# A change to a kernel

A Trainium2 kernel in raw Bass. Each change is traced through the code before it is run; then its result is given, and at the end why.

## The inputs

The reference program's inputs, by name, type and shape:

~~~text
x: float32 [4, 256, 256]
itok_BxS_13_99985: int32 [4, 256]
ctx_2048: float32 [4, 256, 256]
L0_attn_Wq: float32 [256, 256]
L0_attn_Wk: float32 [256, 256]
L0_attn_Wv: float32 [256, 256]
L0_attn_Wo: float32 [256, 256]
L0_attn_Wg1: float32 [256, 16]
L0_attn_Wg2: float32 [16, 256]
L0_attn_norm_weight: float32 [256]
L0_ffn_conv_w: float32 [256, 2]
L0_ffn_Wq: float32 [256, 128]
L0_ffn_Wk: float32 [256, 128]
L0_ffn_Wv: float32 [256, 256]
L0_ffn_Wg: float32 [256, 256]
L0_ffn_router_w: float32 [16, 16, 2]
L0_ffn_Wout: float32 [256, 256]
~~~

## The kernel

This version passes the check below. Parts that the changes do not touch are left out, as marked.

~~~python
from contextlib import ExitStack
import numpy as np
import concourse.bass as bass
from concourse import mybir
ALU = mybir.AluOpType
ACT = mybir.ActivationFunctionType
AX = mybir.AxisListType
F32 = mybir.dt.float32
I32 = mybir.dt.int32
P = 128
B, S, D = 4, 256, 256
TILES = B * S // P
KT = D // P
H, HD = 16, 16
HK = 8
L = B
E = 4
VOCAB = 12500
PER_EXPERT = VOCAB // E
LN_EPS, RMS_EPS = 1e-5, 1e-6
C_IDENT = 0
C_CAUSAL = C_IDENT + P
C_ROPE = C_CAUSAL + P
C_DECAY = C_ROPE + 2 * 2 * HD
C_PARITY = C_DECAY + 2 * H
C_CHUNK = C_PARITY + 2
C_ROPE2 = C_CHUNK + KT
C_TRIL = C_ROPE2 + L * 2 * HK
C_POW = C_TRIL + L * L * H
C_SLOT = C_POW + 1
C_END = C_SLOT + P
SLOTS = 7
ITEMS = [(0, 2), (2, 4), (4, 6), (6, 7)]
GROUPS = [(0, 0, 2), (0, 2, 4), (1, 0, 2), (1, 2, 3), (1, 3, 4)]
LATE = len(GROUPS) - 2
# ... lines 36 to 43 left out
    def rope(positions, dim):
        half = dim // 2
        theta = (np.float32(10000.0) ** (-2.0 * np.arange(half, dtype=np.float32) / np.float32(dim))).astype(np.float32)
        ang = (positions.astype(np.float32)[:, None] * theta[None, :]).astype(np.float64)
        cos, sin = np.cos(ang), np.sin(ang)
        return np.stack([np.concatenate([cos, cos], -1), np.concatenate([-sin, sin], -1)], 1)
# ... lines 50 to 60 left out
def decoder_block(nc, x, tokens, ctx, wq, wk, wv, wo, wg1, wg2, norm_w, conv_w, fwq, fwk, fwv, fwg, router, fwout,
                  consts, out):
    stack = ExitStack()
    with stack:
        def sb(name, shape, dt=F32):
            return stack.enter_context(nc.sbuf_tensor(name, shape, dt))
        bank = [stack.enter_context(nc.psum_tensor(f"bank{i}", [P, 512], F32)) for i in range(8)]
        made = {}
        def S_(name):
            if name not in made:
                made[name] = stack.enter_context(nc.semaphore(name))
            return made[name]
# ... lines 73 to 96 left out
        before = sb("before", [P, 2, E - 1, SLOTS])
# ... lines 98 to 141 left out
        xs_d = [nc.dram_tensor(f"xs_d{c}", (SLOTS * P, D), F32) for c in range(2)]
        ys_d = [nc.dram_tensor(f"ys_d{c}", (SLOTS * P, D), F32) for c in range(2)]
# ... lines 144 to 146 left out
        after = qx[:, :, :, :, :].rearrange("p b k h n -> p (b k h n)")
# ... lines 148 to 185 left out
        def rows(w):
            return w.rearrange("(k p) n -> p k n", p=P)
        def heads(ap, e=HD):
            return ap.rearrange("p (h e) -> p h e", e=e)
        def two(ap):
            return ap.rearrange("p (k n) -> p k n", k=KT)
        def x_bank(t):
            return t if t < 2 else 6 + t % 2
        def pool_pairs(l):
            return (l + 1) // 2
        def h2_bank(j):
            return 7 if j >= L and j % 2 else 2
        def keys_of(j):
            return sum(1 + (i % L < 3) + (i % L < 2) for i in range(j))
        def prev_of(j):
            return sum(2 * (i % L < L - 1) for i in range(j))
        def pair(l):
            return l * (l + 1) // 2
# ... lines 204 to 226 left out
            def fetch_experts(c, s0, s1):
                for s in range(s0, s1):
                    e = eng.value_load(slot_e[0:1, c, s:s + 1], min_val=0, max_val=E - 1)
                    eng.dma_start(slot_w[:, s, :, :], ctxT[:, bass.ds(e, 1), :, :].rearrange("p o k n -> p (o k) n"))\
                       .then_inc(S_(f"slot_w{c}{s}"), 16)
            def load_slots(c):
                eng.wait_ge(S_(f"scattered{c}"), 16 * L)
                if c:
                    eng.wait_ge(S_("xsT_made"), len(ITEMS))
                eng.dma_start(xs[:, :, :], xs_d[c][:, :].rearrange("(s q) d -> q s d", q=P)).then_inc(S_("xs_in"), 16)
            def store_slots(c, m):
                s0, s1 = ITEMS[m]
                n = len(ITEMS) * c + m
                eng.wait_ge(S_("ys_copied"), n + 1)
                eng.dma_start(ys_d[c][s0 * P:s1 * P, :].rearrange("(s q) d -> q s d", q=P),
                              ys[:, n % 2, 0:(s1 - s0) * D].rearrange("p (s d) -> p s d", d=D))\
                   .then_inc(S_(f"ys_stored{c}{m}"), 16)
# ... lines 244 to 259 left out
        def _(eng):
# ... lines 261 to 273 left out
            def sine_part(i):
                eng.wait_ge(S_("rope_tab"), 4 * (i // L + 1))
                if i >= 2:
                    eng.wait_ge(S_("roped"), i - 1)
                eng.wait_ge(S_("qk_silu"), i + 1)
                src = qk[:, i % 2, :].rearrange("p (h s d) -> p h s d", s=2, d=HD // 2)
                dst = rsin[:, i % 2, :].rearrange("p (h s d) -> p h s d", s=2, d=HD // 2)
                tab = rope_tab[:, i // L, 1, :].rearrange("p (h s d) -> p h s d", s=2, d=HD // 2)
                for s in range(2):
                    eng.tensor_tensor(dst[:, :, s, :], src[:, :, 1 - s, :], tab[:, :, s, :], ALU.mult)\
                       .then_inc(S_("sine"), 1)
            def scale_o(i):
                eng.wait_ge(S_("o_rstd"), i + 1)
                if i >= 2:
                    eng.wait_ge(S_("onT_made"), i - 1)
                eng.tensor_tensor(heads(on[:, i % 2, :]), heads(og[:, i % 2, :]),
                                  ors[:, i % 2, :].unsqueeze(2).to_broadcast([P, H, HD]), ALU.mult)\
                   .then_inc(S_("o_normed"), 1)
            def ln_rstd(n, i):
                eng.wait_ge(S_(f"ln{n}_stats"), i + 1)
                eng.tensor_scalar(rstd[:, n, i:i + 1], agg[:, n, i, 1:2], LN_EPS, None, ALU.add)\
                   .then_inc(S_(f"ln{n}_rstd"), 1)
                eng.wait_ge(S_(f"ln{n}_rstd"), 2 * i + 1)
                eng.tensor_tensor(rstd[:, n, i:i + 1], rstd[:, n, i:i + 1], half_neg, ALU.pow)\
                   .then_inc(S_(f"ln{n}_rstd"), 1)
# ... lines 299 to 317 left out
                    eng.wait_ge(S_("turned"), 4 * n + 3)
                    eng.tensor_tensor(dst[:, k, :], dst[:, k, :], wk_sin[:, k, :], ALU.add)\
                       .then_inc(S_("turned"), 1)
            def scatter(j):
                c, l = j // L, j % L
                if l == 0:
                    eng.wait_ge(S_("pos"), 1)
                    eng.wait_ge(S_("xs_zeroed"), 32)
                eng.wait_ge(S_("h1_done"), j + 1)
                eng.indirect_dma_start(xs_d[c][:, :], bass.IndirectOffsetOnAxis(ap=pos[:, l, c:c + 1], axis=0),
                                       h1[:, j, :], None).then_inc(S_(f"scattered{c}"), 16)
            def gather(j):
                c, l = j // L, j % L
                if l == 0:
                    for m in range(len(ITEMS)):
                        eng.wait_ge(S_(f"ys_stored{c}{m}"), 16)
                if c:
                    eng.wait_ge(S_("ln1_sum"), l + 1)
                eng.indirect_dma_start(yg[:, l, :], None, ys_d[c][:, :],
                                       bass.IndirectOffsetOnAxis(ap=pos[:, l, c:c + 1], axis=0))\
                   .then_inc(S_(f"y_back{j}"), 16)
            def attention_round(i):
                if i + 1 < TILES:
                    sine_part(i + 1)
                if 0 <= i - 2:
                    scale_o(i - 2)
                    ln_rstd(0, i - 2)
                if 0 <= i - 3:
                    scatter(i - 3)
                if 1 <= i < L:
                    turn_keys(i)
            def route_weights(g):
                c, l0, l1 = GROUPS[g]
                n = l1 - l0
                eng.wait_ge(S_("d_copied"), 4 * c + l1)
                eng.wait_ge(S_("tanh"), 4 * c + l1)
                eng.tensor_scalar(side[:, c, l0:l1, :], fd[:, c, l0:l1, :], 0.0, 0.5, ALU.is_ge, ALU.subtract)\
                   .then_inc(S_("side"), 1)
                eng.wait_ge(S_("side"), g + 1)
                if g:
                    eng.wait_ge(S_("weights"), g)
                sm = same[:, 0:n * l1 * H].rearrange("p (l m h) -> p l m h", l=n, m=l1)
                eng.tensor_tensor(sm, side[:, c, l0:l1, :].unsqueeze(2).to_broadcast([P, n, l1, H]),
                                  side[:, c, 0:l1, :].unsqueeze(1).to_broadcast([P, n, l1, H]), ALU.mult)\
                   .then_inc(S_("same"), 1)
                eng.tensor_tensor(pick[:, 0:n * H], th[:, c, l0:l1, :].rearrange("p l h -> p (l h)"),
                                  side[:, c, l0:l1, :].rearrange("p l h -> p (l h)"), ALU.mult)\
                   .then_inc(S_("pick"), 1)
                eng.wait_ge(S_("same"), 3 * g + 1)
                eng.tensor_scalar(same[:, 0:n * l1 * H], same[:, 0:n * l1 * H], 2.0, 0.5, ALU.mult, ALU.add)\
                   .then_inc(S_("same"), 1)
                eng.wait_ge(S_("pick"), 2 * g + 1)
                eng.tensor_scalar(pick[:, 0:n * H], pick[:, 0:n * H], 0.5, float(HK) ** -0.5, ALU.add, ALU.mult)\
                   .then_inc(S_("pick"), 1)
                eng.wait_ge(S_("same"), 3 * g + 2)
                eng.tensor_tensor(sm, sm, tril[:, l0:l1, 0:l1, :], ALU.mult).then_inc(S_("same"), 1)
            def weigh_values(g):
                c, l0, l1 = GROUPS[g]
                eng.wait_ge(S_("fv_copied"), L * c + l1)
                if c:
                    eng.wait_ge(S_("f_o"), 2)
                for l in range(max(l0, 1), l1):
                    eng.wait_ge(S_("amat"), L * c + l + 1)
                    a, n = pair(l), pool_pairs(l)
                    eng.tensor_tensor(fpv[:, a * D:(a + n) * D].rearrange("p (m e) -> p m e", e=HD),
                                      fv[:, c, 0:n, :].rearrange("p m (h e) -> p (m h) e", e=HD),
                                      amat[:, a * H:(a + n) * H].unsqueeze(2).to_broadcast([P, n * H, HD]), ALU.mult)\
                       .then_inc(S_("f_pv_pool"), 1)
            def gate_values(g):
                c, l0, l1 = GROUPS[g]
                eng.wait_ge(S_("fg_silu"), L * c + l1)
                eng.wait_ge(S_("f_o"), g + 1)
                for l in range(l0, l1):
                    eng.tensor_tensor(fn[:, l * D:(l + 1) * D], fo[:, l * D:(l + 1) * D], fg[:, L * c + l, :], ALU.mult)\
                       .then_inc(S_("f_weighted"), 1)
            def scale_values(g):
                c, l0, l1 = GROUPS[g]
                eng.wait_ge(S_("f_rstd"), min(g, LATE) + 1)
                eng.wait_ge(S_("f_weighted"), L * c + l1)
                for l in range(l0, l1):
                    if c:
                        eng.wait_ge(S_("fT_made"), l + 1)
                    s = slice(l * D, (l + 1) * D)
                    eng.tensor_tensor(heads(fgo[:, s]), heads(fn[:, s]),
                                      frs[:, l * H:(l + 1) * H].unsqueeze(2).to_broadcast([P, H, HD]), ALU.mult)\
                       .then_inc(S_("f_gated"), 1)
            def root_of_last(g):
                c, l0, l1 = GROUPS[g]
                for l in range(l0, l1):
                    n = L * c + l
                    ln_rstd(2, n)
                    eng.wait_ge(S_("ln2_rstd"), 2 * n + 2)
                    eng.tensor_scalar(shift[:, n:n + 1], agg[:, 2, n, 0:1], rstd[:, 2, n:n + 1], -1.0,
                                      ALU.mult, ALU.mult).then_inc(S_("shift"), 1)
            for i in range(TILES):
                attention_round(i)
            scale_o(6)
            scatter(5)
            ln_rstd(0, 6)
            scale_o(7)
            scatter(6)
            ln_rstd(0, 7)
            scatter(7)
            for l in range(L):
                gather(l)
                ln_rstd(1, l)
            route_weights(0)
            weigh_values(0)
            route_weights(1)
            gate_values(0)
            weigh_values(1)
            scale_values(0)
            gate_values(1)
            scale_values(1)
            for l in range(L):
                gather(L + l)
            for l in range(L):
                ln_rstd(1, L + l)
            root_of_last(0)
            root_of_last(1)
            route_weights(2)
            weigh_values(2)
            route_weights(3)
            gate_values(2)
            weigh_values(3)
            route_weights(4)
            scale_values(2)
            weigh_values(4)
            gate_values(3)
            root_of_last(2)
            gate_values(4)
            scale_values(3)
            scale_values(4)
            root_of_last(3)
            root_of_last(4)
        @block.scalar
        def _(eng):
            eng.dma_start(w_g1[:, :, :], rows(wg1)).then_inc(S_("wg1_in"), 16)
            eng.dma_start(w_g2[:, :], wg2).then_inc(S_("wg2_in"), 16)
            eng.dma_start(w_qk[:, :, 0:D], rows(wq)).then_inc(S_("wqk_in"), 16)
            eng.dma_start(w_qk[:, :, D:2 * D], rows(wk)).then_inc(S_("wqk_in"), 16)
            eng.dma_start(nw[:, :], norm_w.rearrange("(k p) -> p k", p=P), allow_slow_non_contiguous=True)\
               .then_inc(S_("wo_in"), 16)
            eng.dma_start(tok_c[:, :, :], tokens.rearrange("b (c p) -> p b c", p=P), allow_slow_non_contiguous=True)\
               .then_inc(S_("tok_in"), 16)
            eng.wait_ge(S_("zeros"), 2)
            def silu_qk(i):
                eng.wait_ge(S_("qk_made"), i + 1)
                if i >= 2:
                    eng.wait_ge(S_("roped"), i - 1)
                eng.activation(qk[:, i % 2, :], bank[0][:, :], ACT.Silu).then_inc(S_("qk_silu"), 1)
            def copy_v(i):
                eng.wait_ge(S_("v_made"), i + 1)
                if i >= 3:
                    eng.wait_ge(S_("o_made"), i - 2)
                    eng.wait_ge(S_("state_made"), min(i - 2, L))
                eng.activation(v_sb[:, i % 3, :, 0:HD], heads(bank[1][:, 0:D]), ACT.Copy).then_inc(S_("v_copied"), 1)
            def expand_q(i):
                eng.wait_ge(S_("qkT_made"), i + 1)
                if i >= 2:
                    eng.wait_ge(S_("scores_made"), 4 * (i - 1))
                    eng.wait_ge(S_("o_made"), i - 1)
                for r in range(4):
                    rr = slice(32 * r, 32 * r + 32)
                    for par in range(2):
                        eng.activation(qx[rr, i % 2, :, 2 * r + par, :], two(bank[2][rr, 0:2 * P]), ACT.Copy,
                                       scale=con[rr, C_PARITY + par:C_PARITY + par + 1]).then_inc(S_("q_expanded"), 1)
            def copy_oT(i):
                eng.wait_ge(S_("o_made"), i + 1)
                if i >= 2:
                    eng.wait_ge(S_("o_back"), i - 1)
                eng.activation(oT[:, i % 2, :], bank[5][:, :], ACT.Copy).then_inc(S_("oT_copied"), 1)
            def copy_onT(i):
                eng.wait_ge(S_("onT_made"), i + 1)
                if i >= 2:
                    eng.wait_ge(S_("wo_made"), i - 1)
                eng.activation(onT[:, i % 2, :, :], two(bank[6][:, 0:D]), ACT.Copy).then_inc(S_("onT_copied"), 1)
            silu_qk(0)
            copy_v(0)
            for t in range(TILES):
                eng.wait_ge(S_("gate_made"), t + 1)
                eng.activation(gate[:, t, :], bank[4 + t % 2][:, 0:D], ACT.Sigmoid).then_inc(S_("gate_sig"), 1)
            def attention_round(i):
                expand_q(i)
                if i + 1 < TILES:
                    silu_qk(i + 1)
                if i + 1 < TILES:
                    copy_v(i + 1)
                if 0 <= i - 1:
                    copy_oT(i - 1)
                if 0 <= i - 2 and i < TILES - 1:
                    copy_onT(i - 2)
            def copy_xsT(n):
                s0, s1 = ITEMS[n % len(ITEMS)]
                eng.wait_ge(S_("xsT_made"), n + 1)
                if n >= 2:
                    eng.wait_ge(S_("z_made"), n - 1)
                eng.activation(xsT[:, n % 2, :, 0:s1 - s0, :],
                               bank[7][:, :].rearrange("p (k s n) -> p k s n", k=KT, s=2)[:, :, 0:s1 - s0, :], ACT.Copy)\
                   .then_inc(S_("xsT_copied"), 1)
            def silu_z(n):
                s0, s1 = ITEMS[n % len(ITEMS)]
                eng.wait_ge(S_("z_made"), n + 1)
                if n >= 2:
                    eng.wait_ge(S_("activated"), n - 1)
                eng.activation(zsil[:, n % 2, 0:(s1 - s0) * D], bank[0][:, 0:(s1 - s0) * D], ACT.Silu)\
                   .then_inc(S_("z_silu"), 1)
            def copy_ys(n):
                s0, s1 = ITEMS[n % len(ITEMS)]
                eng.wait_ge(S_("y_made"), n + 1)
                if n >= 2:
                    eng.wait_ge(S_(f"ys_stored{(n - 2) // len(ITEMS)}{(n - 2) % len(ITEMS)}"), 16)
                eng.activation(ys[:, n % 2, 0:(s1 - s0) * D], bank[3][:, 0:(s1 - s0) * D], ACT.Copy)\
                   .then_inc(S_("ys_copied"), 1)
            def keep_prev(j):
                eng.wait_ge(S_("conv"), 2 * (j + 1))
                for k in range(KT):
                    eng.activation(prev[:, j % 2, k, :], bank[h2_bank(j)][:, k * P:(k + 1) * P], ACT.Copy,
                                   scale=cw[:, k, 0:1]).then_inc(S_("prev"), 1)
            def silu_conv(j):
                eng.wait_ge(S_("conv"), 2 * (j + 1))
                if j >= 2:
                    eng.wait_ge(S_("f2_made"), j - 1)
                eng.activation(uT[:, j % 2, :, :], conv[:, j % 2, :, :], ACT.Silu).then_inc(S_("uT"), 1)
            def copy_step(j):
                l, c = j % L, j // L
                eng.wait_ge(S_("f2_made"), j + 1)
                eng.activation(fd[:, c, l, :], bank[5][:, D:D + H], ACT.Copy).then_inc(S_("d_copied"), 1)
                eng.activation(th[:, c, l, :], bank[5][:, D:D + H], ACT.Tanh, scale=0.5).then_inc(S_("tanh"), 1)
                if l < 3:
                    eng.activation(keys[c][:, (4 * l + 1) * P:(4 * l + 2) * P], bank[5][:, D + H:D + H + P], ACT.Copy)\
                       .then_inc(S_("fk_copied"), 1)
                eng.activation(fg[:, j, :], bank[5][:, 0:D], ACT.Silu).then_inc(S_("fg_silu"), 1)
                eng.wait_ge(S_("f1_made"), j + 1)
                eng.activation(fq[:, c, l, :], bank[6][:, 0:P], ACT.Silu).then_inc(S_("fq_copied"), 1)
                eng.activation(keys[c][:, 4 * l * P:(4 * l + 1) * P], bank[6][:, 3 * P:4 * P], ACT.Copy)\
                   .then_inc(S_("fk_copied"), 1)
                eng.activation(fv[:, c, l, :], bank[6][:, P:3 * P], ACT.Copy).then_inc(S_("fv_copied"), 1)
                if l < 2:
                    eng.wait_ge(S_("f3_made"), 2 * c + l + 1)
                    eng.activation(keys[c][:, (4 * l + 2) * P:(4 * l + 4 - l) * P], bank[2 * (1 - c)][:, 0:(2 - l) * P],
                                   ACT.Copy)\
                       .then_inc(S_("fk_copied"), 1)
            def square_values(g):
                c, l0, l1 = GROUPS[g]
                eng.wait_ge(S_("f_o"), g + 1)
                if g:
                    eng.wait_ge(S_("f_var"), g)
                eng.activation(fsq[:, l0 * D:l1 * D], fo[:, l0 * D:l1 * D], ACT.Square).then_inc(S_("f_sq"), 1)
            def finish(j):
                eng.wait_ge(S_("shift"), j + 1)
                eng.activation(y[:, j, :], x3[:, j % 4, :], ACT.Identity, bias=shift[:, j:j + 1],
                               scale=rstd[:, 2, j:j + 1]).then_inc(S_("out_done"), 1)
            def copy_fT(g):
                c, l0, l1 = GROUPS[g]
                eng.wait_ge(S_("fT_made"), L * c + l1)
                if g:
                    eng.wait_ge(S_("fout_made"), L * c + l0)
                n = l1 - l0
                eng.activation(fT[:, 0:n, :, :].rearrange("p l k n -> p (l k n)"), bank[1][:, 0:n * D], ACT.Copy)\
                   .then_inc(S_("fT_copied"), 1)
            def step_in(j):
                silu_conv(j)
                if j % L < L - 1:
                    keep_prev(j)
            for i in range(TILES):
                attention_round(i)
            copy_xsT(0)
            silu_z(0)
            copy_onT(5)
            copy_xsT(1)
            copy_oT(7)
            copy_ys(0)
            silu_z(1)
            copy_onT(6)
            copy_xsT(2)
            copy_ys(1)
            silu_z(2)
            copy_xsT(3)
            copy_ys(2)
            copy_onT(7)
            silu_z(3)
            copy_ys(3)
            step_in(0)
            copy_xsT(4)
            copy_step(0)
            silu_z(4)
            step_in(1)
            copy_xsT(5)
            copy_ys(4)
            copy_step(1)
            silu_z(5)
            step_in(2)
            copy_xsT(6)
            copy_ys(5)
            copy_step(2)
            silu_z(6)
            step_in(3)
            copy_xsT(7)
            copy_ys(6)
            copy_step(3)
            silu_z(7)
            square_values(0)
            copy_ys(7)
            copy_fT(0)
            square_values(1)
            copy_fT(1)
            step_in(4)
            copy_step(4)
            step_in(5)
            finish(0)
            finish(1)
            copy_step(5)
            step_in(6)
            finish(2)
            finish(3)
            copy_step(6)
            step_in(7)
            square_values(2)
            copy_step(7)
            square_values(3)
            copy_fT(2)
            square_values(4)
            finish(4)
            finish(5)
            copy_fT(3)
            copy_fT(4)
            finish(6)
            finish(7)
        @block.vector
        def _(eng):
            eng.wait_ge(S_("wg1T_made"), 1)
            eng.tensor_copy(w_g1T[:, :], bank[2][0:HD, 0:D]).then_inc(S_("wg1T_copied"), 1)
            def copy_xT(t):
                eng.wait_ge(S_("xT_made"), t + 1)
                eng.tensor_copy(xT[:, :, t * P:(t + 1) * P], two(bank[x_bank(t)][:, 0:2 * P])).then_inc(S_("xT_copied"), 1)
            copy_xT(0)
            copy_xT(1)
            eng.wait_ge(S_("wg_made"), 1)
            eng.tensor_copy(w_g[:, :, :].rearrange("p k n -> p (k n)"), bank[3][:, :]).then_inc(S_("wg_copied"), 1)
            chain = [0]
            def link(ins):
                chain[0] += 1
                ins.then_inc(S_("dve_chain"), 1)
                eng.wait_ge(S_("dve_chain"), chain[0])
            def mark_experts():
                eng.wait_ge(S_("tok_in"), 16)
                link(eng.tensor_copy(tok_f[:, :, :], tok_c[:, :, :]))
                for e in range(1, E):
                    link(eng.tensor_scalar(ge[:, :, :, e - 1], tok_f[:, :, :], float(e * PER_EXPERT), None, ALU.is_ge))
                eng.tensor_scalar(onehot[:, :, :, 0], ge[:, :, :, 0], -1.0, 1.0, ALU.mult, ALU.add)\
                   .then_inc(S_("onehot"), 1)
                eng.tensor_tensor(onehot[:, :, :, 1:E - 1], ge[:, :, :, 0:E - 2], ge[:, :, :, 1:E - 1], ALU.subtract)\
                   .then_inc(S_("onehot"), 1)
                eng.tensor_copy(onehot[:, :, :, E - 1], ge[:, :, :, E - 2]).then_inc(S_("onehot"), 1)
            def place_tokens():
                eng.wait_ge(S_("ranked"), 1)
                rank = bank[6][:, 0:TILES * E].rearrange("p (b c e) -> p b c e", b=B, c=2)
                total = bank[6][:, TILES * E:TILES * E + 2 * E].rearrange("p (c e) -> p c e", c=2)
                link(eng.tensor_scalar(tiles_of[:, :, :], total, 0.0, None, ALU.is_gt))
                for k in range(1, L):
                    link(eng.scalar_tensor_tensor(out=tiles_of[:, :, :], in0=total, scalar=float(k * P),
                                                  in1=tiles_of[:, :, :], op0=ALU.is_gt, op1=ALU.add))
                link(eng.tensor_scalar(first[:, :, 0:1], tiles_of[:, :, 0:1], 0.0, None, ALU.mult))
                for e in range(1, E):
                    link(eng.tensor_tensor(first[:, :, e:e + 1], first[:, :, e - 1:e], tiles_of[:, :, e - 1:e], ALU.add))
                link(eng.scalar_tensor_tensor(out=ranks[:, :, :, :],
                                              in0=first[:, :, :].unsqueeze(1).to_broadcast([P, B, 2, E]),
                                              scalar=float(P), in1=rank, op0=ALU.mult, op1=ALU.add))
                link(eng.tensor_tensor(ranks[:, :, :, :], ranks[:, :, :, :], onehot[:, :, :, :], ALU.mult))
                link(eng.tensor_reduce(pos_f[:, :, :], ranks[:, :, :, :], AX.X, ALU.add))
                eng.tensor_scalar(pos[:, :, :], pos_f[:, :, :], -1.0, None, ALU.add).then_inc(S_("pos"), 1)
                link(eng.tensor_tensor(before[:, :, :, :],
                                       count[:, 0:SLOTS].unsqueeze(1).unsqueeze(1).to_broadcast([P, 2, E - 1, SLOTS]),
                                       first[:, :, 1:E].unsqueeze(3).to_broadcast([P, 2, E - 1, SLOTS]), ALU.is_ge))
                link(eng.tensor_reduce(slot_f[:, :, :], before[:, :, :, :].rearrange("p c e s -> p c s e"), AX.X, ALU.add))
                eng.tensor_copy(slot_e[:, :, :], slot_f[:, :, :]).then_inc(S_("slots_known"), 1)
            for t in range(2, TILES):
                copy_xT(t)
            mark_experts()
            def inverse_root(dst, src, n, scale, eps, done):
                v, a = newton[:, 0, 0:n], newton[:, 1, 0:n]
                link(eng.tensor_scalar(v, src, scale, eps, ALU.mult, ALU.add))
                link(eng.tensor_scalar(dst.bitcast(I32), v.bitcast(I32), -0.5, float(0x5f3759df), ALU.mult, ALU.add))
                for step in range(3):
                    link(eng.scalar_tensor_tensor(out=a, in0=v, scalar=-0.5, in1=dst, op0=ALU.mult, op1=ALU.mult))
                    link(eng.tensor_tensor(a, a, dst, ALU.mult))
                    last = eng.scalar_tensor_tensor(out=dst, in0=a, scalar=1.5, in1=dst, op0=ALU.add, op1=ALU.mult)
                    if step < 2:
                        link(last)
                last.then_inc(S_(done), 1)
            def rope_cos(i):
                eng.wait_ge(S_("qk_silu"), i + 1)
                eng.wait_ge(S_("rope_tab"), 4 * (i // L + 1))
                eng.tensor_tensor(rcos[:, i % 2, :], qk[:, i % 2, :], rope_tab[:, i // L, 0, :], ALU.mult)\
                   .then_inc(S_("cosine"), 1)
            def rope_add(i):
                eng.wait_ge(S_("cosine"), i + 1)
                eng.wait_ge(S_("sine"), 2 * i + 2)
                if i >= 2:
                    eng.wait_ge(S_("qkT_made"), i - 1)
                    eng.wait_ge(S_("state_made"), min(i - 1, L))
                eng.tensor_tensor(qkr[:, i % 2, :], rcos[:, i % 2, :], rsin[:, i % 2, :], ALU.add)\
                   .then_inc(S_("roped"), 1)
            def copy_kT(i):
                eng.wait_ge(S_("kT_made"), i + 1)
                if i >= 2:
                    eng.wait_ge(S_("scores_made"), 4 * (i - 1))
                eng.tensor_copy(kT[:, i % 2, :, :], two(bank[7][:, 0:D])).then_inc(S_("kT_copied"), 1)
            def mask_scores(i, g):
                eng.wait_ge(S_("scores_made"), 4 * i + g + 1)
                if i >= 2:
                    eng.wait_ge(S_("o_made"), i - 1)
                eng.tensor_tensor(probs[:, i % 2, 4 * g:4 * g + 4, :],
                                  bank[3 + g % 2][:, :].rearrange("p (h n) -> p h n", h=4),
                                  causal.unsqueeze(1).to_broadcast([P, 4, P]), ALU.mult).then_inc(S_("probs"), 1)
            def decay_state(b):
                eng.wait_ge(S_("state_made"), b + 1)
                for f in range(KT):
                    eng.tensor_scalar(state[:, b, f, :], bank[7][:, f * D:(f + 1) * D], con[:, C_CHUNK + f:C_CHUNK + f + 1],
                                      None, ALU.mult).then_inc(S_("state"), 1)
            def gate_o(i):
                eng.wait_ge(S_("o_back"), i + 1)
                if i >= 2:
                    eng.wait_ge(S_("o_normed"), i - 1)
                eng.tensor_tensor(heads(og[:, i % 2, :]), heads(bank[1][:, :], 32)[:, :, 0:HD],
                                  heads(gate[:, i, :]), ALU.mult).then_inc(S_("gated"), 1)
            def norm_o(i):
                eng.wait_ge(S_("gated"), i + 1)
                eng.tensor_tensor(osq[:, i % 2, :], og[:, i % 2, :], og[:, i % 2, :], ALU.mult)\
                   .then_inc(S_("o_squared"), 1)
                eng.wait_ge(S_("o_squared"), i + 1)
                eng.tensor_reduce(oms[:, :], heads(osq[:, i % 2, :]), AX.X, ALU.add).then_inc(S_("o_ms"), 1)
                eng.wait_ge(S_("o_ms"), i + 1)
                if i >= 2:
                    eng.wait_ge(S_("o_normed"), i - 1)
                inverse_root(ors[:, i % 2, :], oms[:, :], H, 1.0 / HD, RMS_EPS, "o_rstd")
            def ln_stats(n, i, xin):
                eng.wait_ge(S_(f"ln{n}_sum"), i + 1)
                eng.bn_stats(stats[:, n, i % 2, :], xin).then_inc(S_(f"ln{n}_bn"), 1)
                eng.wait_ge(S_(f"ln{n}_bn"), i + 1)
                eng.bn_aggr(agg[:, n, i, :], stats[:, n, i % 2, :]).then_inc(S_(f"ln{n}_stats"), 1)
            def ln_apply(n, i, dst, xin, done):
                eng.wait_ge(S_(f"ln{n}_rstd"), 2 * i + 2)
                eng.tensor_scalar(dst, xin, agg[:, n, i, 0:1], rstd[:, n, i:i + 1], ALU.subtract, ALU.mult)\
                   .then_inc(S_(done), 1)
            def residual1(i):
                eng.wait_ge(S_("wo_made"), i + 1)
                if i >= 2:
                    eng.wait_ge(S_("h1_done"), i - 1)
                eng.tensor_tensor(x1[:, i % 2, :], bank[6][:, D:2 * D], x_sb[:, i, :], ALU.add)\
                   .then_inc(S_("ln0_sum"), 1)
                ln_stats(0, i, x1[:, i % 2, :])
# ... lines 771 to 812 left out
            def activate(n):
                s0, s1 = ITEMS[n % len(ITEMS)]
                eng.wait_ge(S_("z_silu"), n + 1)
                if n >= 2:
                    eng.wait_ge(S_("y_made"), n - 1)
                m = (s1 - s0) * D
                eng.tensor_tensor(aT[:, n % 2, 0:s1 - s0, :, :].rearrange("p s f n -> p (s f n)"), zsil[:, n % 2, 0:m],
                                  bank[0][:, 0:m], ALU.mult).then_inc(S_("activated"), 1)
            def residual2(j):
                eng.wait_ge(S_(f"y_back{j}"), 16)
                if j >= 2:
                    eng.wait_ge(S_("h2_done"), j - 1)
                eng.tensor_tensor(x2[:, j % 2, :], yg[:, j % L, :], h1[:, j, :], ALU.add)\
                   .then_inc(S_("ln1_sum"), 1)
                ln_stats(1, j, x2[:, j % 2, :])
            def conv_step(j):
                l = j % L
                eng.wait_ge(S_("h2T_made"), j + 1)
                if j >= 2:
                    eng.wait_ge(S_("uT"), j - 1)
                for k in range(KT):
                    if l == 0:
                        eng.tensor_scalar(conv[:, j % 2, k, :], bank[h2_bank(j)][:, k * P:(k + 1) * P], cw[:, k, 1:2], None, ALU.mult)\
                           .then_inc(S_("conv"), 1)
                    else:
                        eng.wait_ge(S_("prev"), prev_of(j - 1) + k + 1)
                        eng.scalar_tensor_tensor(out=conv[:, j % 2, k, :], in0=bank[h2_bank(j)][:, k * P:(k + 1) * P],
                                                 scalar=cw[:, k, 1:2], in1=prev[:, (j - 1) % 2, k, :],
                                                 op0=ALU.mult, op1=ALU.add).then_inc(S_("conv"), 1)
# ... lines 842 to 869 left out
            def weigh_pairs(g):
                c, l0, l1 = GROUPS[g]
                n = l1 - l0
                wg = wgt[:, 0:n * l1 * H].rearrange("p (l m h) -> p l m h", l=n, m=l1)
                eng.wait_ge(S_("weights"), g + 1)
                eng.wait_ge(S_("f_dots"), g + 1)
                for l in range(l0, l1):
                    a, b = pair(l), pair(l + 1)
                    eng.tensor_tensor(amat[:, a * H:b * H].rearrange("p (m h) -> p m h", h=H),
                                      dots[:, a * H:b * H].rearrange("p (m h) -> p m h", h=H),
                                      wg[:, l - l0, 0:l + 1, :], ALU.mult).then_inc(S_("amat"), 1)
            def weigh_values(g):
                c, l0, l1 = GROUPS[g]
                eng.wait_ge(S_("fv_copied"), L * c + l1)
                for l in range(l0, l1):
                    eng.wait_ge(S_("amat"), L * c + l + 1)
                    if l == 0:
                        if c:
                            eng.wait_ge(S_("f_sq"), 2)
                            eng.wait_ge(S_("f_weighted"), L)
                        a, n, m = 0, 1, 0
                        dst = fo[:, 0:D]
                    else:
                        m = pool_pairs(l)
                        a, n = pair(l) + m, l + 1 - m
                        dst = fpv[:, a * D:(a + n) * D]
                    eng.tensor_tensor(dst.rearrange("p (m e) -> p m e", e=HD),
                                      fv[:, c, m:m + n, :].rearrange("p m (h e) -> p (m h) e", e=HD),
                                      amat[:, a * H:(a + n) * H].unsqueeze(2).to_broadcast([P, n * H, HD]), ALU.mult)\
                       .then_inc(S_("f_pv"), 1)
            def sum_values(g):
                c, l0, l1 = GROUPS[g]
                for l in range(max(l0, 1), l1):
                    a, b = pair(l), pair(l + 1)
                    eng.wait_ge(S_("f_pv"), L * c + l + 1)
                    eng.wait_ge(S_("f_pv_pool"), 3 * c + l)
                    if c:
                        eng.wait_ge(S_("f_sq"), 2)
                        eng.wait_ge(S_("f_weighted"), L)
                    ins = eng.tensor_reduce(fo[:, l * D:(l + 1) * D],
                                            fpv[:, a * D:b * D].rearrange("p (m n) -> p n m", n=D), AX.X, ALU.add)
                ins.then_inc(S_("f_o"), 1)
            def head_var(g):
                c, l0, l1 = GROUPS[g]
                eng.wait_ge(S_("f_sq"), g + 1)
                eng.tensor_reduce(fvar[:, l0 * H:l1 * H], heads(fsq[:, l0 * D:l1 * D]), AX.X, ALU.add)\
                   .then_inc(S_("f_var"), 1)
            def head_rstd(g0, g1):
                c, l0, l1 = GROUPS[g0][0], GROUPS[g0][1], GROUPS[g1][2]
                s = slice(l0 * H, l1 * H)
                eng.wait_ge(S_("f_var"), g1 + 1)
                if c:
                    eng.wait_ge(S_("f_gated"), L)
                inverse_root(frs[:, s], fvar[:, s], (l1 - l0) * H, 1.0 / HD, LN_EPS, "f_rstd")
            def residual3(g):
                c, l0, l1 = GROUPS[g]
                eng.wait_ge(S_("fout_made"), L * c + l1)
                for l in range(l0, l1):
                    j = L * c + l
                    if j >= 4:
                        eng.wait_ge(S_("out_done"), j - 3)
                    eng.tensor_tensor(x3[:, j % 4, :], bank[4][:, (l - l0) * D:(l - l0 + 1) * D], h2[:, j, :],
                                      ALU.add).then_inc(S_("ln2_sum"), 1)
                for l in range(l0, l1):
                    ln_stats(2, L * c + l, x3[:, l, :])
            def scale1(i):
                ln_apply(0, i, h1[:, i, :], x1[:, i % 2, :], "h1_done")
            def scale2(j):
                ln_apply(1, j, h2[:, j, :], x2[:, j % 2, :], "h2_done")
            for i in range(TILES):
                attention_round(i)
            activate(0)
            residual1(5)
            gate_o(6)
            norm_o(6)
            activate(1)
            scale1(5)
            gate_o(7)
            residual1(6)
            norm_o(7)
            activate(2)
            scale1(6)
            activate(3)
            residual1(7)
            scale1(7)
            residual2(0)
            residual2(1)
            scale2(0)
            conv_step(0)
            scale2(1)
            residual2(2)
            residual2(3)
            scale2(2)
            scale2(3)
            activate(4)
            conv_step(1)
            activate(5)
            pair_dots(0)
            pair_weights(0)
            conv_step(2)
            weigh_pairs(0)
            weigh_values(0)
            activate(6)
            sum_values(0)
            conv_step(3)
            head_var(0)
            head_rstd(0, 0)
            activate(7)
            pair_dots(1)
            pair_weights(1)
            weigh_pairs(1)
            weigh_values(1)
            sum_values(1)
            head_var(1)
            head_rstd(1, 1)
            residual3(0)
            residual2(4)
            residual2(5)
            scale2(4)
            conv_step(4)
            scale2(5)
            residual2(6)
            conv_step(5)
            residual2(7)
            scale2(6)
            scale2(7)
            residual3(1)
            conv_step(6)
            pair_dots(2)
            pair_weights(2)
            weigh_pairs(2)
            weigh_values(2)
            conv_step(7)
            sum_values(2)
            pair_dots(3)
            pair_weights(3)
            weigh_pairs(3)
            weigh_values(3)
            head_var(2)
            head_rstd(2, 2)
            sum_values(3)
            pair_dots(4)
            pair_weights(4)
            weigh_pairs(4)
            weigh_values(4)
            head_var(3)
            sum_values(4)
            residual3(2)
            head_var(4)
            head_rstd(3, 4)
            residual3(3)
            residual3(4)
        @block.tensor
        def _(eng):
            def transpose2(dst, src):
                for k in range(KT):
                    last = eng.transpose(dst[:, k * P:(k + 1) * P], src[:, k * P:(k + 1) * P], ident)
                return last
            def project(dst, lhsT, w):
                for k in range(KT):
                    last = eng.matmul(dst, lhsT[:, k, :], w[:, k, :], start=(k == 0), stop=(k == KT - 1))
                return last
            eng.wait_ge(S_("consts_in"), 16)
            eng.wait_ge(S_("wg1_in"), 16)
            for k in range(KT):
                last = eng.transpose(bank[2][0:HD, k * P:(k + 1) * P], w_g1[:, k, :], ident)
            last.then_inc(S_("wg1T_made"), 1)
            def transpose_x(t):
                eng.wait_ge(S_(f"x_in{t // 2}"), 16)
                if t >= 4:
                    eng.wait_ge(S_("xT_copied"), t - 1)
                transpose2(bank[x_bank(t)], x_sb[:, t, :]).then_inc(S_("xT_made"), 1)
            transpose_x(0)
            transpose_x(1)
            eng.wait_ge(S_("wg2_in"), 16)
            eng.wait_ge(S_("wg1T_copied"), 1)
            for k in range(KT):
                last = eng.matmul(bank[3][:, k * D:(k + 1) * D], w_g1T[:, k * P:(k + 1) * P], w_g2[:, :],
                                  start=True, stop=True)
            last.then_inc(S_("wg_made"), 1)
            def proj_qkv(i):
                xt = xT[:, :, i * P:(i + 1) * P]
                if i == 0:
                    eng.wait_ge(S_("xT_copied"), 2)
                    eng.wait_ge(S_("wqk_in"), 32)
                else:
                    eng.wait_ge(S_("qk_silu"), i)
                project(bank[0][:, :], xt, w_qk[:, :, :]).then_inc(S_("qk_made"), 1)
                if i == 0:
                    eng.wait_ge(S_("wv_in"), 16)
                else:
                    eng.wait_ge(S_("v_copied"), i)
                if i >= 3:
                    eng.wait_ge(S_("gated"), i - 2)
                project(bank[1][:, 0:D], xt, w_v[:, :, :]).then_inc(S_("v_made"), 1)
            def transpose_qk(i):
                eng.wait_ge(S_("roped"), i + 1)
                if i:
                    eng.wait_ge(S_("q_expanded"), 8 * i)
                transpose2(bank[2], qkr[:, i % 2, 0:D]).then_inc(S_("qkT_made"), 1)
                if i:
                    eng.wait_ge(S_("kT_copied"), i)
                    eng.wait_ge(S_("state"), KT * min(i, L))
                transpose2(bank[7], qkr[:, i % 2, D:2 * D]).then_inc(S_("kT_made"), 1)
            def scores(i, g):
                eng.wait_ge(S_("q_expanded"), 8 * i + 8)
                eng.wait_ge(S_("kT_copied"), i + 1)
                done = 4 * i + g
                if done >= 2:
                    eng.wait_ge(S_("probs"), done - 1)
                else:
                    eng.wait_ge(S_("ctxT_copied"), 4)
                eng.matmul(bank[3 + g % 2][:, :], kT[:, i % 2, g // 2, :],
                           qx[:, i % 2, g // 2, 4 * (g % 2):4 * (g % 2) + 4, :].rearrange("p h n -> p (h n)"),
                           start=True, stop=True).then_inc(S_("scores_made"), 1)
            def attend(i):
                if i:
                    eng.wait_ge(S_("oT_copied"), i)
                else:
                    eng.wait_ge(S_("gate_sig"), TILES)
                eng.wait_ge(S_("v_copied"), i + 1)
                if i >= L:
                    eng.wait_ge(S_("state"), KT * (i - L + 1))
                for g in range(4):
                    eng.wait_ge(S_("probs"), 4 * i + g + 1)
# ... lines 1095 to 1105 left out
            def make_state(i):
                eng.wait_ge(S_("kT_copied"), i + 1)
                eng.wait_ge(S_("v_copied"), i + 1)
                for f in range(KT):
                    last = eng.matmul(bank[7][:, f * D:(f + 1) * D], qkr[:, i % 2, D + f * P:D + (f + 1) * P],
                                      v_sb[:, i % 3, 8 * f:8 * f + 8, :].rearrange("p h e -> p (h e)"),
                                      start=True, stop=True)
                last.then_inc(S_("state_made"), 1)
            def turn_back(i):
                eng.wait_ge(S_("oT_copied"), i + 1)
                eng.wait_ge(S_("v_copied"), min(i + 3, TILES))
                if i:
                    eng.wait_ge(S_("gated"), i)
                for g in range(4):
                    last = eng.transpose(bank[1][:, g * P:(g + 1) * P], oT[:, i % 2, g * P:(g + 1) * P], ident)
                last.then_inc(S_("o_back"), 1)
# ... lines 1122 to 1130 left out
            def transpose_experts():
                eng.wait_ge(S_("ctx_in"), 16)
                eng.wait_ge(S_("gate_sig"), TILES)
                for n in range(4):
                    if n >= 2:
                        eng.wait_ge(S_("ctxT_copied"), n - 1)
                    for k in range(KT):
                        for r in range(KT):
                            last = eng.transpose(bank[3 + n % 2][:, k * D + r * P:k * D + (r + 1) * P],
                                                 ctx_sb[:, n, r, k * P:(k + 1) * P], ident)
                    last.then_inc(S_("ctxT_made"), 1)
# ... lines 1142 to 1173 left out
            def transpose_on(i):
                eng.wait_ge(S_("o_normed"), i + 1)
                if i:
                    eng.wait_ge(S_("ln0_sum"), i)
                else:
                    eng.wait_ge(S_("pos"), 1)
                transpose2(bank[6], on[:, i % 2, :]).then_inc(S_("onT_made"), 1)
            def project_o(i):
                if i == 0:
                    eng.wait_ge(S_("wo_scaled"), 2)
                eng.wait_ge(S_("onT_copied"), i + 1)
                project(bank[6][:, D:2 * D], onT[:, i % 2, :, :], w_o[:, :, :]).then_inc(S_("wo_made"), 1)
# ... lines 1186 to 1214 left out
            def slots_down(n):
                m = n % len(ITEMS)
                s0, s1 = ITEMS[m]
                eng.wait_ge(S_("activated"), n + 1)
                if n:
                    eng.wait_ge(S_("ys_copied"), n)
                else:
                    eng.wait_ge(S_("probs"), 4 * TILES)
                for q in range(s0, s1):
                    for f in range(KT):
                        last = eng.matmul(bank[3][:, (q - s0) * D:(q - s0 + 1) * D], aT[:, n % 2, q - s0, f, :],
                                          slot_w[:, q, f, :], start=(f == 0), stop=(f == KT - 1))
                last.then_inc(S_("y_made"), 1)
            def transpose_h2(j):
                eng.wait_ge(S_("h2_done"), j + 1)
                if j == 0:
                    eng.wait_ge(S_("q_expanded"), 8 * TILES)
                elif j <= L:
                    eng.wait_ge(S_("conv"), 2 * j)
                    eng.wait_ge(S_("prev"), prev_of(j))
                    eng.wait_ge(S_("fk_copied"), keys_of(j))
                else:
                    eng.wait_ge(S_("conv"), 2 * (j - 1))
                    eng.wait_ge(S_("prev"), prev_of(j - 1))
                    if j == L + 1:
                        eng.wait_ge(S_("xsT_copied"), 2 * len(ITEMS))
                transpose2(bank[h2_bank(j)], h2[:, j, :]).then_inc(S_("h2T_made"), 1)
            def project_step(j):
                eng.wait_ge(S_("uT"), j + 1)
                l = j % L
                if j:
                    eng.wait_ge(S_("fg_silu"), j)
                else:
                    eng.wait_ge(S_("turned"), 4 * KT * 3)
                    eng.wait_ge(S_("wd"), 2)
                    eng.wait_ge(S_("oT_copied"), TILES)
                n = D + H + (P if l < 3 else 0)
                project(bank[5][:, 0:n], uT[:, j % 2, :, :], f_w2[:, :, 0:n]).then_inc(S_("f2_made"), 1)
                if j:
                    eng.wait_ge(S_("fv_copied"), j)
                else:
                    eng.wait_ge(S_("wv_centred"), 2)
                    eng.wait_ge(S_("ln0_sum"), TILES)
                project(bank[6][:, :], uT[:, j % 2, :, :], f_w1[:, :, :]).then_inc(S_("f1_made"), 1)
                if l < 2:
                    if j < L:
                        eng.wait_ge(S_("turned"), 4 * KT * 3)
                        eng.wait_ge(S_("prev"), prev_of(j + 1))
                    elif j == L:
                        eng.wait_ge(S_("activated"), 2 * len(ITEMS))
                    else:
                        eng.wait_ge(S_("fk_copied"), keys_of(j))
                    project(bank[2 * (1 - j // L)][:, 0:(2 - l) * P], uT[:, j % 2, :, :], f_w3[:, :, 0:(2 - l) * P])\
                        .then_inc(S_("f3_made"), 1)
            def transpose_f(g):
                c, l0, l1 = GROUPS[g]
                eng.wait_ge(S_("f_gated"), L * c + l1)
                if g:
                    eng.wait_ge(S_("fT_copied"), g)
                else:
                    eng.wait_ge(S_("gated"), TILES)
                for l in range(l0, l1):
                    transpose2(bank[1][:, (l - l0) * D:(l - l0 + 1) * D], fgo[:, l * D:(l + 1) * D])\
                        .then_inc(S_("fT_made"), 1)
            def project_out(g):
                c, l0, l1 = GROUPS[g]
                eng.wait_ge(S_("fT_copied"), g + 1)
                if g:
                    eng.wait_ge(S_("ln2_sum"), L * c + l0)
                for l in range(l0, l1):
                    project(bank[4][:, (l - l0) * D:(l - l0 + 1) * D], fT[:, l - l0, :, :], f_out[:, :, :])\
                        .then_inc(S_("fout_made"), 1)
            for i in range(TILES - 1):
                attention_round(i)
            transpose_qk(7)
            attend(6)
            for g in range(4):
                scores(7, g)
            turn_slots(0)
            slots_up(0)
            transpose_on(5)
            turn_back(6)
            turn_slots(1)
            project_o(5)
            attend(7)
            slots_down(0)
            slots_up(1)
            turn_back(7)
            transpose_on(6)
            turn_slots(2)
            project_o(6)
            slots_down(1)
            slots_up(2)
            turn_slots(3)
            slots_down(2)
            transpose_on(7)
            slots_up(3)
            project_o(7)
            slots_down(3)
            transpose_h2(0)
            turn_slots(4)
            project_step(0)
            slots_up(4)
            transpose_h2(1)
            turn_slots(5)
            slots_down(4)
            project_step(1)
            slots_up(5)
            transpose_h2(2)
            turn_slots(6)
            slots_down(5)
            project_step(2)
            slots_up(6)
            transpose_h2(3)
            turn_slots(7)
            slots_down(6)
            project_step(3)
            slots_up(7)
            slots_down(7)
            transpose_f(0)
            project_out(0)
            transpose_f(1)
            project_out(1)
            transpose_h2(4)
            project_step(4)
            transpose_h2(5)
            project_step(5)
            transpose_h2(6)
            project_step(6)
            transpose_h2(7)
            project_step(7)
            transpose_f(2)
            project_out(2)
            transpose_f(3)
            project_out(3)
            transpose_f(4)
            project_out(4)
_INS = ["x", "itok_BxS_13_99985", "ctx_2048", "L0_attn_Wq", "L0_attn_Wk", "L0_attn_Wv", "L0_attn_Wo", "L0_attn_Wg1",
        "L0_attn_Wg2", "L0_attn_norm_weight", "L0_ffn_conv_w", "L0_ffn_Wq", "L0_ffn_Wk", "L0_ffn_Wv", "L0_ffn_Wg",
        "L0_ffn_router_w", "L0_ffn_Wout"]
def kernel(**inputs):
    import numpy as _np
    import concourse.bacc as _bacc
    from concourse import mybir as _mybir
    from concourse.bass_utils import run_bass_kernel_spmd as _run
    nc = _bacc.Bacc("TRN2", target_bir_lowering=False, num_devices=1)
    arrays, args = {}, []
    for name in _INS:
        a = _np.ascontiguousarray(inputs[name])
        arrays[f"in_{name}"] = a
        args.append(nc.dram_tensor(f"in_{name}", a.shape, _mybir.dt.from_np(a.dtype), kind="ExternalInput").ap())
    c = shape_constants()
    arrays["shape_constants"] = c
    args.append(nc.dram_tensor("shape_constants", c.shape, _mybir.dt.float32, kind="ExternalInput").ap())
    args.append(nc.dram_tensor("out", (B, S, D), _mybir.dt.float32, kind="ExternalOutput").ap())
    decoder_block(nc, *args)
    r = _run(nc, [arrays], core_ids=[0])
    return r.results[0]["out"]
~~~

## The check

Each version is built for the chip and then run in the instruction-level simulator with its race detector on. The run must end, and the outputs must be finite and agree with the reference within bounds. A version can fail by a data race, a semaphore race, a deadlock, NaN or inf, wrong values, a read of memory that it has not written, or a refusal by the build. The simulator fills memory that was never written with NaN and refuses most reads of bytes that still belong to an earlier tile.

## Change 1, to the kernel above

~~~diff
--- before.py
+++ after.py
@@ -420,6 +420,7 @@
             scatter(7)
             for l in range(L):
                 gather(l)
+            for l in range(L):
                 ln_rstd(1, l)
             route_weights(0)
             weigh_values(0)
@@ -1333,11 +1334,11 @@
             slots_down(7)
             transpose_f(0)
             project_out(0)
-            transpose_f(1)
-            project_out(1)
             transpose_h2(4)
             project_step(4)
             transpose_h2(5)
+            transpose_f(1)
+            project_out(1)
             project_step(5)
             transpose_h2(6)
             project_step(6)
~~~

### Trace

1. The diff, in order.
 - Hunk 1 (the queue holding `gather`, `scatter` and `ln_rstd`): `gather(0..3)` now all precede `ln_rstd(1, 0..3)`. It touches `yg`, `ys_d[0]`, `pos`, `rstd[:, 1, ...]`, and semaphores `ys_stored0m`, `y_back0..3`, `ln1_stats`, `ln1_rstd`.
 - Hunk 2 (tensor queue): `transpose_f(1)` and `project_out(1)` move from before `transpose_h2(4)` to after `transpose_h2(5)`. It touches banks 1, 4, 2, 7, 5, 6 and 0, and among the semaphores `fT_made`, `fout_made`, `fT_copied`, `uT`, `h2T_made`. No shapes change.

2. Hunk 1, waits. `gather(0)` has l == 0 and waits `ys_stored00` to `ys_stored03` at 16. For c = 0 the `if c:` wait on `ln1_sum` is skipped, so `gather(1..3)` add no wait. Could an early gather wait on work behind it? The stores follow `copy_ys(0..3)`, which need `y_made` and `xsT` work, and nothing there needs `ln1_rstd`. No cycle arises here.

3. Hunk 1, memory. `gather(l)` writes `yg[:, l, :]`, a separate row per l, with its own semaphore `y_back{l}`. `residual2(l)` waits 16 on it before reading `yg[:, j % L, :]`. Rows are reused only by `gather(4+l)`, which waits `ln1_sum` at l + 1. The full 16 on a dedicated semaphore means landed data by the Trainium skill's DMA page, so the missing `ln_rstd` between gathers uncovers nothing.

4. Hunk 1, the delayed `ln_rstd(1, 0)`. It waits `ln1_stats` at 1, incremented by `ln_stats(1, 0, ...)` inside `residual2(0)`, which needs only `y_back0`. Vector then runs `residual2(1)` and `scale2(0)`, which waits `ln1_rstd` at 2. The gathers ahead do not depend on these, so the values still arrive in the sequence 2, 4, 6, 8. Hunk 1 is sound.

5. Hunk 2, tensor queue in its new sequence: `transpose_f(0)`, `project_out(0)`, `transpose_h2(4)`, `project_step(4)`, `transpose_h2(5)`, `transpose_f(1)`, `project_out(1)`, `project_step(5)`. `GROUPS[0]` is (0, 0, 2), so `transpose_f(0)` takes `fT_made` to 2. `GROUPS[1]` is (0, 2, 4), so only `transpose_f(1)` takes it to 4.

6. `transpose_h2(4)`: j = 4 = L, so it waits `h2_done` 5, `conv` 8, `prev` at `prev_of(4)` = 6 and `fk_copied` at `keys_of(4)` = 3 + 3 + 2 + 1 = 9. Do these depend on group 1's transpose? Vector reaches `residual2(4)` and `scale2(4)` after `residual3(0)`, which needs `fout_made` 2, given by `project_out(0)`. `residual3(1)`, needing 4, stands much later, after `scale2(7)`. The gathers for c = 1 follow `scale_values(1)`, whose c = 0 branch has no `fT_made` wait. So `transpose_h2(4)` can proceed, into bank 2.

7. `project_step(4)` opens with `eng.wait_ge(S_("uT"), j + 1)`, that is `uT` at 5. The line that supplies it is in `silu_conv`: `eng.activation(uT[:, j % 2, :, :], ...).then_inc(S_("uT"), 1)`, once per j. `silu_conv(0..3)` leave 4; the fifth is `silu_conv(4)`, inside `step_in(4)`.

8. Where is `step_in(4)` on the scalar queue? The unchanged list reads `square_values(0)`, `copy_ys(7)`, `copy_fT(0)`, `square_values(1)`, `copy_fT(1)`, `step_in(4)`, `copy_step(4)`. `copy_fT(1)` first waits `fT_made` at L*0 + 4 = 4. The Trainium skill's PSUM page states that the ScalarE queue is strict FIFO, and the wait sits in that engine's own program, so `step_in(4)` cannot pass it.

9. Can `fT_made` reach 4 another way? Its increment is in `transpose_f`, one per l; calls 0 and 1 give 2 + 2. The second call now stands behind `project_step(4)` on the tensor queue. Tensor waits `uT` 5 (value 4); scalar waits `fT_made` 4 (value 2). Each increment lies behind the other wait. The reordering TensorE does is pulling weight loads ahead, not passing a wait, so the cycle is closed.

10. Vector: `conv_step(4)` may finish, giving `conv` 10, but nobody consumes it. `conv_step(5)` then needs `h2T_made` 6 from `transpose_h2(5)`, which is also behind the stuck `project_step(4)`. So Vector stops as well.

11. Bank use before the stop: bank 2 was last read under `fk_copied` 9, `conv` and `prev`, all awaited by `transpose_h2(4)`. Banks 1 and 4 get no new overlap, since the moved calls are never reached. The unseen parts (`attend`, `pair_dots` and others) do not enter the cycle.

12. Weighing: hunk 1 closes, while hunk 2 makes a circular wait between `project_step(4)` and `copy_fT(1)` that holds on every schedule. No race is met before it. The forecast is a hang.

Verdict before the run: it deadlocks (chance of passing: 2 in 100).

### Result

The version deadlocked.

~~~text
DeadlockException: Deadlock detected!
simulate(): machine quiescent with 17 timeline(s) still parked — deadlock:
  core 0 I-1086: parked on SemWait { wait: SyncWait { sync_type: semaphore, id: 184, ant_name: Some("fT_made"), wait_mode: sem_ge_imm, wait_value: Some(4), wait_reg: None }, receive_overhead_ns: 4 }
  core 0 I-1979: parked on SemWait { wait: SyncWait { sync_type: semaphore, id: 244, ant_name: Some("h2T_made"), wait_mode: sem_ge_imm, wait_value: Some(6), wait_reg: None }, receive_overhead_ns: 11 }
  core 0 I-3145: parked on SemWait { wait: SyncWait { sync_type: semaphore, id: 209, ant_name: Some("uT"), wait_mode: sem_ge_imm, wait_value: Some(5), wait_reg: None }, receive_overhead_ns: 12 }
  core 0 I-318: parked on SemWait { wait: SyncWait { sync_type: semaphore, id: 140, ant_name: Some("out_done"), wait_mode: sem_ge_imm, wait_value: Some(1), wait_reg: None }, receive_overhead_ns: 0 }
  core 0 I-627: parked on SemWait { wait: SyncWait { sync_type: semaphore, id: 160, ant_name: Some("ln1_stats"), wait_mode: sem_ge_imm, wait_value: Some(8), wait_reg: None }, receive_overhead_ns: 35 }
[cut]
~~~

## Trying a fix

Steps 7 to 9 found this: the message's `uT` 5 is `project_step(4)`, and its `fT_made` 4 is `copy_fT(1)`. The scalar queue needs the matching move: `copy_fT(1)` behind `copy_step(4)`. That keeps the new tensor order, which undoing hunk 2 would lose. The message is cut.

~~~diff
--- before.py
+++ after.py
@@ -623,7 +623,7 @@
             copy_fT(0)
             square_values(1)
-            copy_fT(1)
             step_in(4)
             copy_step(4)
+            copy_fT(1)
             step_in(5)
             finish(0)
~~~

`step_in(4)` now supplies `uT` 5, so `project_step(4)`, `transpose_h2(5)` and `transpose_f(1)` can run before `copy_fT(1)` needs `fT_made` 4. `residual3(1)` stands behind `conv_step(5)`, which needs only `h2T_made` 6, `uT` 4 and `prev` 8, so no new cycle shows. Counts stay the same. Bank 1, bank 4 and `fT` keep their waits. The remaining risk is buffer sharing in left-out lines, which looks small. Chance of passing: 92 in 100.

The patched version passed the check.

The pass confirms that the scalar move breaks the cycle, with both hunks of the change still in place. It cures the fault: no wait is loosened, and `project_step(4)` precedes `transpose_f(1)` anyway. It gives up `copy_fT(1)` running ahead of `step_in(4)`, which the new tensor order rules out. Hunk 1 was not tested alone, so it is not proven by itself, and the patched version was not run on a chip.

## Why change 1 failed

The rule comes from the code and the message: a wait must not stand before the work that lets its supplier run. In the first kernel `transpose_f(1)` preceded `transpose_h2(4)` on the tensor queue, and that protected `copy_fT(1)` standing ahead of `step_in(4)`. A chip would hang too, since the Trainium skill's hang page lists unsatisfiable semaphore waits as a cause (not run).

The trace in hindsight. The forecast was right, and steps 7 to 9 decided it. The message prints the two awaited values, not the values reached; those come from the code. Step 10's further stop, at `conv_step(5)`, is printed as well.

Steps 7 to 9 use printed lines; steps 2 and 6 also lean on work that is partly left out, such as `turn_slots`, `slots_up` and the calls of `store_slots`. The parked `ln1_stats` 8 belongs to `ln_rstd(1, 7)`, which waits for `residual2(7)` behind `conv_step(5)`, so it is downstream of the cycle and no fault of hunk 1. The patched version keeps the gather loop of hunk 1 and passes, and no second fault showed.

To carry over. When a call is moved later on one engine's queue, list the calls it now follows and check that none of them waits on an increment which, directly or through other engines, comes only after a wait for the moved call.
